# A change to a kernel

A Trainium2 kernel in Tile for eight cores. Each change is traced through the code before it is run; then its result is given, and at the end why.

## The inputs

From the reference program:

~~~python
kernel_name = 'mk_audio_tower_d2_tok_audfeat512_r4_1dc763'
~~~

The reference program's inputs, by name, type and shape, before any split over the cores:

~~~text
x: bfloat16 [64, 256, 64]
L0_tok_weight: bfloat16 [128, 192]
L0_tok_bias: bfloat16 [1, 128]
L0_attn_W_v: bfloat16 [128, 128]
L0_attn_W_theta: bfloat16 [128, 128]
L0_ffn_Wq: bfloat16 [1024, 128]
L0_ffn_bq: bfloat16 [1024]
L0_ffn_keys: bfloat16 [8, 2, 128, 64]
L0_ffn_w_down_embed: bfloat16 [16384, 128]
L0_ffn_w_up_embed: bfloat16 [16384, 128]
L1_attn_Wq: bfloat16 [128, 512]
L1_attn_Wk: bfloat16 [128, 512]
L1_attn_Wv: bfloat16 [128, 512]
L1_attn_Wo: bfloat16 [512, 128]
L1_attn_bo: bfloat16 [128]
L1_ffn_attn_w: bfloat16 [128, 1]
L1_ffn_attn_b: bfloat16 [1]
L1_ffn_gate_w: bfloat16 [128, 8]
L1_ffn_gate_b: bfloat16 [8]
L1_ffn_w1: bfloat16 [8, 128, 512]
L1_ffn_b1: bfloat16 [8, 512]
L1_ffn_w2: bfloat16 [8, 512, 128]
L1_ffn_b2: bfloat16 [8, 128]
~~~

## The kernel

This version passes the check below. Parts that the changes do not touch are left out, as marked.

~~~python
import numpy as np
import ml_dtypes
import concourse.bass as bass
import concourse.tile as tile
from concourse import mybir
BF = mybir.dt.bfloat16
F32 = mybir.dt.float32
I32 = mybir.dt.int32
U32 = mybir.dt.uint32
ALU = mybir.AluOpType
ACTF = mybir.ActivationFunctionType
AX = mybir.AxisListType
PSUM = bass.MemoryType.PSUM
DRAM = bass.MemoryType.DRAM
B, S, D = 8, 85, 128
N = B * S
HALF = 4 * S
CP, CH = 12, 8
DT = [(0, 106), (106, 106), (212, 106), (318, 108)]
GT = [(425, 128), (552, 128)]
DEND = 425
GXB = 108 * 128 * 2
GROUPS = [(5, 8), (0, 5)]
POSTS = [(5, 8), (2, 5), (0, 2)]
SETS = [(2, 8), (0, 2)]
GMAX = 5 * S
TX = 108
def input_shard_spec():
    return {"x": (("core_a", "core_b", "hbm"), None, None)}
class K:
    def __init__(self, tc, ins, outs):
        self.tc, self.nc, self.ins, self.outs = tc, tc.nc, ins, outs
    def const(self, arr, dt, name, back=False):
        nc = self.nc
        t = self.wt(list(arr.shape), dt, name) if back else self.wp.tile(list(arr.shape), dt, name=name)
        src = nc.inline_tensor(arr, name="c_" + name)
        eng = nc.sync if back else nc.scalar
        eng.dma_start(out=t[:], in_=src[tuple(slice(None) for _ in arr.shape)])
        return t
    def pin(self):
        self.nc.scalar.preload_act_table_set("natural_log_exp_and_others")
    def bankpair(self):
        return self.psX.tile([128, 2, 512], F32, name="px2")
    def bank(self, dt=F32):
        return self.psM.tile([128, 512 if dt == F32 else 1024], dt, name="pm")
    def scratch(self, dt=F32):
        return self.psY.tile([128, 512 if dt == F32 else 1024], dt, name="py")
    def bankc(self, dt=F32):
        return self.psC.tile([128, 512 if dt == F32 else 1024], dt, name="pc")
    def layernorm(self, h, out, lo, hi):
        nc = self.nc
        n = hi - lo
        hb = self.lp.tile([128, GMAX], BF, name="ln_hb")
        nc.scalar.copy(hb[:, 0:n], h[:, lo:hi])
        yield 1
        mp = self.bank()
        nc.tensor.matmul(mp[:, 0:n], self.onesd[:], hb[:, 0:n], start=True, stop=True)
        yield 1
        xc = self.lp.tile([128, GMAX], F32, name="ln_xc")
        nc.vector.tensor_tensor(out=xc[:, 0:n], in0=h[:, lo:hi], in1=mp[:, 0:n], op=ALU.subtract)
        yield 1
        sq = self.lp.tile([128, GMAX], BF, name="ln_hb")
        nc.scalar.activation(out=sq[:, 0:n], in_=xc[:, 0:n], func=ACTF.Square)
        yield 1
        vp = self.bank()
        nc.tensor.matmul(vp[:, 0:n], self.onesd[:], sq[:, 0:n], start=True, stop=True)
        yield 1
        rs = self.lp.tile([128, GMAX], F32, name="ln_rs")
        nc.scalar.activation(out=rs[:, 0:n], in_=vp[:, 0:n], func=ACTF.Ln, bias=self.eps[:])
        yield 1
        nc.scalar.activation(out=rs[:, 0:n], in_=rs[:, 0:n], func=ACTF.Exp, scale=-0.5)
        yield 1
        nc.vector.tensor_tensor(out=out[:, lo:hi], in0=xc[:, 0:n], in1=rs[:, 0:n], op=ALU.mult)
    def run(self):
        tc, nc, ins = self.tc, self.nc, self.ins
        from contextlib import ExitStack
        with ExitStack() as es:
            P = lambda **k: es.enter_context(tc.tile_pool(**k))
            T = dict(reuse_waits="tile")
# ... lines 80 to 82 left out
            self.ip = P(name="gidx", bufs=1, **T)
            self.gp = P(name="g", bufs=4, **T)
            self.gt2 = P(name="g2", bufs=2, **T)
            self.pw = P(name="pw", bufs=1, **T)
            self.wa = P(name="wa", bufs=1, **T)
            self.wo = 0
            with ExitStack() as ds:
                D = lambda **k: ds.enter_context(tc.tile_pool(**k))
                self.sp = D(name="ps", bufs=2, **T)
                self.ap = D(name="arena", bufs=1, **T)
                self.fo = 0
                with ExitStack() as pst:
                    self.psum(pst, "f", 2, 2, 2)
                    self.setup()
                    self.front_weights()
                    for _ in zip(self.front(0), self.front(1)):
                        pass
                    self.peer_weights()
                    self.build_tables()
                with ExitStack() as pst:
                    self.psum(pst, "d", 2, 1, 1, 2)
                    self.dense()
            with tc.tile_pool(name="bw", bufs=1, **T) as self.bw, tc.tile_pool(name="bs", bufs=4, **T) as self.sp, tc.tile_pool(name="bs2", bufs=2, **T) as self.sq, ExitStack() as pst:
                self.psum(pst, "b", 2, 4, 0)
                with tc.manual_schedule(engines={mybir.EngineType.PE, mybir.EngineType.Activation, mybir.EngineType.DVE}):
                    self.back_weights()
                    self.back()
    def bwt(self, shape, dt, name):
        return self.bw.tile(shape, dt, name=name)
    def wt(self, shape, dt, name):
        size = int(np.prod(shape[1:])) * (2 if dt == BF else 4)
        t = self.wa.tile(shape, dt, name=name, offset=self.wo)
        self.wo += (size + 31) // 32 * 32
        assert self.wo <= 32768
        return t
    def fa(self, shape, dt, name):
        size = int(np.prod(shape[1:])) * (2 if dt == BF else 4)
        t = self.ap.tile(shape, dt, name=name, offset=self.fo)
        self.fo += (size + 31) // 32 * 32
        assert self.fo <= GXB
        return t
    def at(self, shape, dt, name, off):
        return self.ap.tile(shape, dt, name=name, offset=off)
    def step(self):
        live = []
        for c in self.live:
            if next(c, None) is not None:
                live.append(c)
        self.live = live
        if self.gchunks and self.gpos <= self.clock and not self.live:
            self.start_chunk()
    def start_chunk(self):
        c = self.gather_chunk(*self.gchunks.pop(0))
        next(c)
        self.live.append(c)
        self.gpos += 7.8
    def flush(self, n):
        while self.gchunks and self.gchunks[0][0] < n:
            self.clock = max(self.clock, self.gpos)
            self.step()
        while self.live:
            self.step()
    def psum(self, stack, tag, x, m, c, y=0):
        for n, b in (("psX", x), ("psM", m), ("psC", c), ("psY", y)):
            if b:
                setattr(self, n, stack.enter_context(self.tc.tile_pool(name=n + tag, bufs=b, space=PSUM, reuse_waits="tile")))
    def setup(self):
# ... lines 150 to 163 left out
        self.onesd = wp.tile([128, 128], BF, name="onesd")
        nc.vector.memset(self.onesd[:], 1.0 / 128)
        self.ones = wp.tile([128, GMAX], BF, name="ones")
        nc.vector.memset(self.ones[:], 1.0)
        self.eps = wp.tile([128, 1], F32, name="eps")
        nc.vector.memset(self.eps[:], 1e-5)
# ... lines 170 to 175 left out
        self.codes = wp.tile([128, 128], I32, name="codes")
        nc.gpsimd.iota(self.codes[:], [[1, 128]], base=0, channel_multiplier=0)
        self.identf = self.const(np.eye(128).astype(np.float32), F32, "identf")
        self.wdn, self.wu = [], self.pw.tile([128, 128, 128], BF, name="wu")
        wd = ins["L0_ffn_w_down_embed"].rearrange("(i j) d -> i j d", j=128)
        wu = ins["L0_ffn_w_up_embed"].rearrange("(i j) d -> i j d", j=128)
        for c in range(8):
# ... lines 183 to 185 left out
            nc.sync.dma_start(out=t[:], in_=wd[:, js, :])
            self.wdn.append(t)
        self.awk = wp.tile([128, 512], BF, name="awk")
        self.xn1 = wp.tile([128, N], BF, name="xn1")
        self.ek0 = wp.tile([128, 4, 3 * S], BF, name="ek0")
        self.table = self.dp.tile([16384, 256], BF, name="table")
        self.iota = self.pw.tile([128, 128, CP], BF, name="iota")
        nc.gpsimd.iota(self.iota[:], [[1, 128], [0, CP]], base=0, channel_multiplier=0, allow_small_or_imprecise_dtypes=True)
    def load_back(self):
        nc, ins = self.nc, self.ins
        bf = ml_dtypes.bfloat16
        def row(name, n, src):
            t = self.wt([1, n], BF, name=name)
            nc.sync.dma_start(out=t[:], in_=src)
            return t
        one = lambda ap: ap.rearrange("(a b) -> a b", a=1)
        self.aw = []
        for k in "qv":
            t = self.wt([128, 512], BF, name="aw" + k)
            nc.sync.dma_start(out=t[:], in_=ins["L1_attn_W" + k][:, :])
            self.aw.append(t)
        self.awo = self.wt([128, 4, 128], BF, name="awo")
        nc.sync.dma_start(out=self.awo[:], in_=ins["L1_attn_Wo"].rearrange("(c p) o -> p c o", p=128))
        self.mask = self.const(np.triu(np.ones((S, S))).astype(bf), BF, "mask", True)
        bo = np.zeros((128, 2))
        bo[0:64, 0] = 1
# ... lines 212 to 220 left out
        self.b2r = self.wt([1, 8, 128], BF, name="b2r")
        nc.sync.dma_start(out=bc[0:4], in_=ins["L1_ffn_b1"].rearrange("e (c p) -> c e p", p=128))
        nc.sync.dma_start(out=self.b2r[:], in_=one(ins["L1_ffn_b2"].rearrange("e o -> (e o)")).rearrange("a (e o) -> a e o", e=8))
        self.blk = self.const(np.kron(np.eye(4), np.ones((1, S))).astype(bf), BF, "blk", True)
        self.w1 = self.wt([128, 8, 512], BF, name="w1")
        nc.sync.dma_start(out=self.w1[:], in_=ins["L1_ffn_w1"].rearrange("e d h -> d e h"))
        self.w2 = self.wt([128, 32, 128], BF, name="w2")
# ... lines 228 to 231 left out
        self.xn2 = self.wt([128, N], BF, "xn2")
        self.gates = self.wt([128, 8, 2], F32, "gates")
        self.pick = self.wt([128, 8, 2], U32, "pick")
    def back_weights(self):
        nc = self.nc
        pa = self.bank()
        nc.tensor.matmul(pa[:, 0:128], self.faw[:], self.ones[0:1, 0:128], start=True, stop=True)
        nc.vector.tensor_copy(out=self.awb[:], in_=pa[:, 0:128])
        nc.vector.tensor_copy(out=self.fabr[:], in_=self.fab[:].to_broadcast([1, 128]))
        nc.tensor.matmul(pa[:, 128:136], self.ones[0:1, 0:128], self.fgb[:], start=True, stop=True)
        nc.vector.tensor_copy(out=self.gbb[:], in_=pa[:, 128:136])
    def front_weights(self):
# ... lines 244 to 247 left out
        pt = self.bank(BF)
# ... lines 249 to 255 left out
        self.h = self.wp.tile([128, N], F32, name="h")
        self.q = self.wp.tile([128, N], BF, name="q")
# ... lines 258 to 263 left out
        lo, hi = hf * HALF, hf * HALF + HALF
        p1, p2 = self.bank(BF), self.bankc(BF)
# ... lines 266 to 279 left out
        for _ in self.layernorm(h, xn, lo, hi):
# ... lines 281 to 289 left out
        pk = self.bank()
# ... lines 291 to 294 left out
        po = self.bankc()
# ... lines 296 to 302 left out
        for _ in self.layernorm(h, q, lo, hi):
            yield
        yield
    def peer_weights(self):
        nc, wp = self.nc, self.wp
        kt = self.fa([128, 8, 128], BF, "kt")
        pt = self.bankc(BF)
# ... lines 310 to 316 left out
        M = self.pw.tile([128, 8, 2, 128], BF, name="M")
        bias = self.pw.tile([1, 8, 2, 128], BF, name="bias")
# ... lines 319 to 337 left out
    def build_tables(self):
        nc = self.nc
        tv = self.table[:, :].rearrange("(i j) (s d) -> i j s d", j=128, s=2)
        self.wdT = self.wa.tile([128, 128, 128], BF, name="wdT", offset=0)
        for c in range(8):
            js = slice(c * 16, c * 16 + 16)
            il = self.at([128, 16, 2, 128], BF, "il%d" % (c % 2), GXB + 32768 + 8192 * (c % 2))
            nc.gpsimd.tensor_copy(out=il[:, :, 0, :], in_=self.wdn[c][:])
            nc.gpsimd.tensor_copy(out=il[:, :, 1, :], in_=self.wu[:, js, :])
            nc.gpsimd.dma_start(out=tv[:, js, :, :], in_=il[:])
        nc.sync.dma_start(out=self.awk[:], in_=self.ins["L1_attn_Wk"][:, :])
    def wdt_unit(self, c):
        nc = self.nc
        pt = self.psX.tile([128, 2048], BF, name="px2")
        for j in range(16):
            nc.tensor.transpose(pt[:, j * 128:(j + 1) * 128], self.wdn[c][:, j, :], self.identb[:])
        dst, src = self.wdT[:, c * 16:c * 16 + 16, :], pt[:].rearrange("p (a b) -> p a b", b=128)
        if c % 2:
            nc.scalar.copy(dst, src)
        else:
            nc.vector.tensor_copy(out=dst, in_=src)
    def route(self, n0, T, ex):
        nc, sp = self.nc, self.sp
        Mf = self.M[:].rearrange("d h c e -> d (h c e)")
        bf = self.bias[:].rearrange("d h c e -> d (h c e)")
        v = sp.tile([128, 8, 2, 8], F32, name="v16")
        def scores(j):
            ps = self.scratch()
            nc.tensor.matmul(ps[0:T, :], self.q[:, n0:n0 + T], Mf[:, j * 512:(j + 1) * 512], start=True, stop=False)
            nc.tensor.matmul(ps[0:T, :], self.ones[0:1, 0:T], bf[:, j * 512:(j + 1) * 512], start=False, stop=True)
            return ps
        nxt = scores(0)
        for j in range(4):
            yield 1
            ps = nxt
            sc = sp.tile([128, 4, 128], I32, name="sc")
# ... lines 374 to 379 left out
        c1 = sp.tile([128, 8, 8], I32, name="c1")
        c2 = sp.tile([128, 8, 8], I32, name="c2")
        nc.vector.tensor_scalar(out=c1[0:T], in0=v[0:T, :, 0, :].bitcast(I32), scalar1=127, scalar2=7, op0=ALU.bitwise_and, op1=ALU.logical_shift_left)
        nc.vector.tensor_scalar(out=c2[0:T], in0=v[0:T, :, 1, :].bitcast(I32), scalar1=127, scalar2=None, op0=ALU.bitwise_and)
        sm = sp.tile([128, 8, 20], F32, name="sm")
        cc = sp.tile([128, 8, 20], I32, name="cc")
        for (a0, na, nb, o) in ((0, 1, 8, 0), (1, 1, 4, 8), (2, 2, 2, 12), (4, 4, 1, 16)):
            shp = [T, 8, na, nb]
            def bc(ap_a, ap_b):
                return ap_a.unsqueeze(3).to_broadcast(shp), ap_b.unsqueeze(2).to_broadcast(shp)
            if na == 1:
                A = lambda t: t.to_broadcast([T, 8, nb])
# ... lines 392 to 407 left out
        top = sp.tile([128, 8, 8], F32, name="top")
        for hh in range(8):
            nc.vector.max(out=top[0:T, hh, :], in_=sm[0:T, hh, :])
        code = self.ip.tile([128, 8, 8], I32, name="code%d" % n0)
# ... lines 412 to 415 left out
    def soft(self, name, n):
        nc = self.nc
        ex = self.ip.tile([128, n, 8, 8], F32, name="ex" + name)
        nc.gpsimd.memset(ex[:], 0.0)
        return ex
    def softmax(self, ex, n):
        nc = self.nc
        nc.scalar.activation(out=ex[:], in_=ex[:], func=ACTF.Exp)
        es = self.sp.tile([128, n, 8], F32, name="es%d" % n)
        nc.vector.tensor_reduce(out=es[:], in_=ex[:], axis=AX.X, op=ALU.add)
        nc.vector.reciprocal(out=es[:], in_=es[:])
        wt = self.sp.tile([128, n, 64], BF, name="wt%d" % n)
        nc.vector.tensor_tensor(out=wt[:].rearrange("p r (h k) -> p r h k", h=8), in0=ex[:], in1=es[:].unsqueeze(3).to_broadcast([128, n, 8, 8]), op=ALU.mult)
        return wt
    def gather_idx(self, n0, T, code):
        nc, sp = self.nc, self.sp
        P = T // 2
        cw = sp.tile([128, 64], F32, name="cw")
        nc.vector.tensor_copy(out=cw[0:T, :].rearrange("p (h k) -> p h k", h=8), in_=code[0:T])
        pt = self.scratch()
        nc.tensor.transpose(pt[0:64, 0:T], cw[0:T, :], self.identf[0:T, 0:T])
        idx = self.ip.tile([128, 64], U32, name="idx%d" % n0)
        pv = pt[0:64, 0:T].rearrange("p (a t) -> p a t", t=2)
        for t in range(2):
            nc.vector.tensor_copy(out=idx[t * 64:t * 64 + 64, 0:P], in_=pv[:, :, t])
        return idx
    def gather_wm(self, n0, T, wt, idx):
        nc, sp = self.nc, self.sp
        P = T // 2
        wm = self.ip.tile([128, 64, 2], BF, name="wm%d" % n0)
        nc.vector.memset(wm[:], 0.0)
        pt = self.scratch(BF)
        nc.tensor.transpose(pt[0:64, 0:T], wt[0:T, :], self.identb[0:T, 0:T])
        pv = pt[0:64, 0:T].rearrange("p (a t) -> p a t", t=2)
        for t in range(2):
            nc.vector.tensor_copy(out=wm[t * 64:t * 64 + 64, 0:P, t], in_=pv[:, :, t])
        skip = 1 if n0 == GT[1][0] else 0
        return [(n0 + 2 * c0, min(CH, P - c0), idx, wm, c0, skip if c0 == 0 else 0) for c0 in range(0, P, CH)]
    def gather_chunk(self, n0, n, idx, wm, c0, skip):
        nc = self.nc
        g = self.gp.tile([128, CH, 256], BF, name="g")
# ... lines 457 to 466 left out
        gt = self.gt2.tile([128, CH, 128], BF, name="gt")
# ... lines 468 to 470 left out
        px, po = pxo[:, 0:2 * n], pxo[:, 32:32 + 2 * n]
        for j in range(n):
            nc.tensor.matmul(px[:, 2 * j:2 * j + 2], gt[:, j, :], self.q[:, n0 + 2 * j:n0 + 2 * j + 2], start=True, stop=True)
        ge = self.gt2.tile([128, 2 * CH], BF, name="ge")
        if self.in_back:
            x = self.gt2.tile([128, 2 * CH], F32, name="gex")
            u = self.gt2.tile([128, 2 * CH], F32, name="geu")
# ... lines 478 to 489 left out
        V = self.gt2.tile([128, 2 * CH], BF, name="V")
# ... lines 491 to 496 left out
    def dense_ij(self, n0, T, code):
        nc, sp = self.nc, self.sp
        P = T // 2
        ij = sp.tile([128, 2, 64], I32, name="ij")
# ... lines 501 to 503 left out
        cw = sp.tile([128, 2, 64], BF, name="cwb")
        nc.vector.tensor_copy(out=cw[0:T], in_=ij[0:T])
        pt = self.scratch(BF)
        nc.tensor.transpose(pt[:, 0:T], cw[0:T].rearrange("p a b -> p (a b)"), self.identb[0:T, 0:T])
        ijw = self.ip.tile([128, 3, 64], BF, name="ijw%d" % n0)
# ... lines 509 to 513 left out
    def dense_w(self, T, wt, ijw):
        nc = self.nc
        P = T // 2
        pt = self.scratch(BF)
        nc.tensor.transpose(pt[0:64, 0:T], wt[0:T, :], self.identb[0:T, 0:T])
        pv = pt[0:64, 0:T].rearrange("p (a t) -> p a t", t=2)
        for t in range(2):
            nc.vector.tensor_copy(out=ijw[t * 64:t * 64 + 64, 2, 0:P], in_=pv[:, :, t])
    def dense_x(self, n0, T, gx):
        nc = self.nc
        for j0 in range(0, 128, 4):
            ps = self.scratch()
            for j in range(4):
                nc.tensor.matmul(ps[:, j * T:(j + 1) * T], self.wdT[:, j0 + j, :], self.q[:, n0:n0 + T], start=True, stop=True)
            nc.scalar.activation(out=gx[:, 0:T, j0:j0 + 4].rearrange("p n j -> p j n"), in_=ps[:, 0:4 * T].rearrange("p (j n) -> p j n", n=T), func=ACTF.Gelu_apprx_tanh)
            yield 1
    def onehot(self, k, c0):
# ... lines 531 to 534 left out
        A = self.at([128, 128, CP], BF, "ohA%d" % u, 2 * GXB + 3072 * u)
# ... lines 536 to 543 left out
        nc.vector.tensor_tensor(out=Bm[:, :, 0:cn], in0=io, in1=bc(1), op=ALU.is_equal)
    def g_matmul(self, k, c0, g0, n, AB):
        A, Bm = AB
        pg = self.bankpair()
        for j in range(n):
            for t in range(2):
                pr = slice(t * 64, t * 64 + 64)
                self.nc.tensor.matmul(pg[:, t, j * 128:(j + 1) * 128], A[pr, :, g0 + j], Bm[pr, :, g0 + j], start=True, stop=True)
        return pg
    def g_evac(self, pg, n, direct):
        src = pg[:, :, 0:n * 128].rearrange("p t (j e) -> p j t e", e=128)
        if direct:
            return src
        self.ng = (self.ng + 1) % 3
        gs = self.at([128, 8, 128], BF, "gs%d" % self.ng, 2 * GXB + 12288 + 2048 * self.ng)
        self.nc.scalar.copy(gs[:, 0:2 * n, :].rearrange("p (j t) e -> p j t e", t=2), src)
        return gs[:, 0:2 * n, :]
    def g_apply(self, src, k, c0, g0, n, direct):
        r0 = 2 * (c0 + g0)
        gv = self.gx[k][:, r0:r0 + 2 * n, :]
        if direct:
            gv = gv.rearrange("p (j t) e -> p j t e", t=2)
        self.nc.vector.tensor_tensor(out=gv, in0=src, in1=gv, op=ALU.mult)
    def up(self, k):
        nc = self.nc
        n0, T = DT[k]
        po = self.bankc()
        for j in range(128):
            nc.tensor.matmul(po[:, 0:T], self.wu[:, j, :], self.gx[k][:, 0:T, j], start=(j == 0), stop=(j == 127))
            if j % 8 == 7:
                yield 1
        m = min(T, DEND - n0)
        nc.vector.tensor_tensor(out=self.h[:, n0:n0 + m], in0=self.h[:, n0:n0 + m], in1=po[:, 0:m], op=ALU.add)
    def late_routes(self):
# ... lines 578 to 581 left out
        for m in (2, 3):
            yield from self.route(*DT[m], ex[:, m - 1])
            self.ijw.append(self.dense_ij(*DT[m], self.code))
            yield 1
        wt = self.softmax(ex, 3)
# ... lines 587 to 589 left out
        for m in (2, 3):
            self.dense_w(DT[m][1], wt[:, m - 1, :], self.ijw[m])
            yield 1
    def dense(self):
        nc, tc = self.nc, self.tc
        E = mybir.EngineType
        self.in_back = False
        self.gchunks, self.live = [], []
        self.clock = self.gpos = 0.0
        self.nu = self.ng = 0
# ... lines 600 to 602 left out
        gx[0] = gx[2] = self.at([128, TX, 128], BF, "gx0", 0)
        xg = self.dense_x(*DT[0], gx[0])
        def xunits():
            for c in range(8):
                self.wdt_unit(c)
                yield
            for _ in xg:
                yield
        xu = xunits()
        with tc.manual_schedule(engines={E.PE}):
            for _ in self.route(*GT[0], ex[:, 2]):
                next(xu, None)
                next(xu, None)
            idx = self.gather_idx(*GT[0], self.code)
            for k in range(2):
                for _ in self.route(*DT[k], ex[:, k]):
                    for _ in range(3):
                        next(xu, None)
                ijw.append(self.dense_ij(*DT[k], self.code))
            wt = self.softmax(ex, 3)
            for k in range(2):
                self.dense_w(DT[k][1], wt[:, k, :], ijw[k])
            self.gchunks += self.gather_wm(*GT[0], wt[:, 2, :], idx)
            for _ in xu:
                pass
        gx[1] = gx[3] = self.at([128, TX, 128], BF, "gx1", GXB)
        late = self.late_routes()
        with tc.manual_schedule(engines={E.PE, E.Activation, E.DVE}):
            chunks = [(k, c0) for k, t in enumerate(DT) for c0 in range(0, t[1] // 2, CP)]
            for _ in self.onehot(*chunks[0]):
                pass
            AB = {chunks[0]: self.AB}
            groups = []
            for ci, (k, c0) in enumerate(chunks):
                cn = min(CP, DT[k][1] // 2 - c0)
                groups += [(ci, k, c0, g0, min(4, cn - g0)) for g0 in range(0, cn, 4)]
            per = [sum(1 for g in groups if g[1] == k) for k in range(len(DT))]
            oh, ohk, prev = None, None, None
            ups, x2, done, pos = [], self.dense_x(*DT[1], gx[1]), 0, 0
            m = 1
            pg = self.g_matmul(*groups[0][1:], AB[chunks[0]])
            for i, (ci, k, c0, g0, n) in enumerate(groups):
                if g0 == 0:
                    if oh is not None:
                        for _ in oh:
                            pass
                    oh = None
                    if ci + 1 < len(chunks):
                        oh, ohk = self.onehot(*chunks[ci + 1]), chunks[ci + 1]
                        next(oh)
                        AB[ohk] = self.AB
                src = self.g_evac(pg, n, False)
                if i + 1 < len(groups):
                    nx = groups[i + 1]
                    if nx[0] != ci and oh is not None:
                        for _ in oh:
                            pass
                        oh = None
                    pg = self.g_matmul(*nx[1:], AB[chunks[nx[0]]])
                pos += 1
                for _ in range(2 * m):
                    if x2 is not None:
                        next(x2, None)
                m = (16 * pos + per[k] - 1) // per[k] - done
                done += m
                if prev is not None:
                    self.g_apply(*prev)
                prev = (src, k, c0, g0, n, False)
                if oh is not None:
                    next(oh, None)
                for _ in range(m):
                    if ups and next(ups[0], None) is None:
                        ups.pop(0)
                if i + 1 == len(groups) or groups[i + 1][1] != k:
                    self.g_apply(*prev)
                    prev, done, pos, m = None, 0, 0, 0
                    for u in ups:
                        for _ in u:
                            pass
                    for _ in x2 or ():
                        pass
                    if k == len(DT) - 2:
                        self.load_back()
                    ups = [self.up(k)] if k + 1 < len(DT) else []
                    x2 = self.dense_x(*DT[k + 2], gx[k + 2]) if k + 2 < len(DT) else None
                if late is not None:
                    if next(late, None) is None:
                        late = None
                    self.clock += 1.0
                self.clock += 1.75
                self.step()
            self.flush(N)
            up = self.up(len(DT) - 1)
            self.pin()
            for _ in self.attn_pre(*GROUPS[0], self.ek0):
                next(up, None)
                next(up, None)
            for _ in up:
                pass
        self.in_back = True
    def back(self):
        (a0, a1), (b0, b1) = GROUPS
        eka, ekb = self.ek0, self.bw.tile([128, 4, GMAX], BF, name="ek1")
        ata, atb = [self.bw.tile([128, 4, GMAX], BF, name="at%d" % k) for k in range(2)]
        todo = [(b, a0, eka, ata) for b in range(a0, a1)]
        live, side, tick, stage = [], [self.attn_pre(b0, b1, ekb)], 0, 0
        posts = [(p, ata if p[0] >= a0 else atb, a0 if p[0] >= a0 else b0) for p in POSTS]
        def sides():
            return [g for g in side if next(g, None) is not None]
        ndone = 0
        order = list(range(a0, a1)) + sorted(range(b0, b1), key=lambda b: (b < SETS[1][1], b))
        while True:
            if tick % 2 == 0 and todo:
                b, g0, ek, at = todo.pop(0)
                live.append([0, b, self.attn_seq(b * S, (b - g0) * S, ek, at)])
            for j, e in enumerate(sorted(live, key=lambda e: (1, 4, 6, 7, 2, 3, 5, 0).index(e[0]))):
                next(e[2])
                e[0] += 1
                if j == 1:
                    side = sides()
            ndone += sum(1 for e in live if e[0] == 8)
            live = [e for e in live if e[0] < 8]
            side = sides()
            tick += 1
            if stage == 0 and not side:
                todo += [(b, b0, ekb, atb) for b in order[a1 - a0:]]
                stage = 1
            if stage == 1 and len(posts) > 1 and set(order[:ndone]) >= set(range(*posts[0][0])):
                side.append(self.attn_post(*posts.pop(0)))
            if stage == 1 and not todo and not live and len(posts) == 1:
                break
        while side:
            side = sides()
        self.fill = self.attn_post(*posts[0])
        for _ in range(11):
            next(self.fill)
        for g0, g1 in SETS:
            self.experts(g0, g1)
            for _ in self.fill:
                pass
            self.exchange(g0, g1)
    def attn_pre(self, b0, b1, ek):
        nc = self.nc
        lo, hi = b0 * S, b1 * S
        n = hi - lo
        yield from self.layernorm(self.h, self.xn1, lo, hi)
        yield 1
        for c in range(4):
            pk = self.bank()
            nc.tensor.matmul(pk[:, 0:n], self.awk[:, c * 128:(c + 1) * 128], self.xn1[:, lo:hi], start=True, stop=True)
            nc.scalar.activation(out=ek[:, c, 0:n], in_=pk[:, 0:n], func=ACTF.Exp)
            yield 1
    def attn_post(self, p, at, off):
        nc = self.nc
        b0, b1 = p
        lo, hi = b0 * S, b1 * S
        n, o = hi - lo, lo - off * S
        po = self.bank()
        for c in range(4):
            nc.tensor.matmul(po[:, 0:n], self.awo[:, c, :], at[:, c, o:o + n], start=(c == 0), stop=False)
        nc.tensor.matmul(po[:, 0:n], self.abo[:], self.ones[0:1, 0:n], start=False, stop=True)
        yield 1
        nc.vector.tensor_tensor(out=self.h[:, lo:hi], in0=po[:, 0:n], in1=self.h[:, lo:hi], op=ALU.add)
        yield from self.layernorm(self.h, self.xn2, lo, hi)
        yield 1
        yield from self.gate(b0, b1)
    def attn_seq(self, c0, l0, ek, at):
        nc, sp = self.nc, self.sp
        xs = self.xn1[:, c0:c0 + S]
        ls = slice(l0, l0 + S)
        pqb, pvb = self.bank(), self.bank()
        nc.tensor.matmul(pqb[0:S, :], xs, self.aw[0][:], start=True, stop=True)
        nc.tensor.matmul(pvb[0:S, :], xs, self.aw[1][:], start=True, stop=True)
        va = sp.tile([S, 8, 65], BF, name="va")
        nc.vector.memset(va[:, :, 64:65], 1.0)
        nc.scalar.copy(va[:, :, 0:64], pvb[0:S, :].rearrange("p (h e) -> p h e", h=8))
        pq = pqb[0:S, :].rearrange("p (h e) -> p h e", h=8)
        qm = sp.tile([S, 8], F32, name="qm")
        yield 1
        nc.vector.tensor_reduce(out=qm[:], in_=pq, axis=AX.X, op=ALU.max)
        qs = sp.tile([S, 8, 64], F32, name="qs")
        nc.vector.tensor_tensor(out=qs[:], in0=pq, in1=qm[:].unsqueeze(2).to_broadcast([S, 8, 64]), op=ALU.subtract)
        qe = sp.tile([S, 8, 64], BF, name="qe")
        nc.scalar.activation(out=qe[:], in_=qs[:], func=ACTF.Exp)
        yield 1
        pt = self.bank(BF)
        for c in range(4):
            nc.tensor.transpose(pt[:, c * 86:c * 86 + S], qe[:, 2 * c:2 * c + 2, :].rearrange("p a b -> p (a b)"), self.identb[0:S, 0:S])
        qt = sp.tile([128, 4, S], BF, name="qt")
        nc.scalar.copy(qt[:], pt[:, 0:344].rearrange("p (c n) -> p c n", c=4)[:, :, 0:S])
        yield 1
        sT = sp.tile([S, 2, 4, S], BF, name="sT")
        pss = self.bankpair()
        for c in range(4):
            for a in range(2):
                pr = slice(a * 64, a * 64 + 64)
                nc.tensor.matmul(pss[0:S, a, c * S:(c + 1) * S], ek[pr, c, ls], qt[pr, c, :], start=True, stop=True)
        yield 1
        for a in range(2):
            nc.vector.tensor_tensor(out=sT[:, a], in0=pss[0:S, a, 0:4 * S].rearrange("m (c n) -> m c n", c=4), in1=self.mask[:].unsqueeze(1).to_broadcast([S, 4, S]), op=ALU.mult)
        yield 1
        pn = self.bankpair()
        for c in range(4):
            nc.tensor.matmul(pn[0:S, 0, 264 + 2 * c:266 + 2 * c], qt[:, c, :], self.bones[:], start=True, stop=True)
        for hh in range(8):
            nc.tensor.matmul(pn[0:S, hh // 4, (hh % 4) * 65:(hh % 4) * 65 + 65], sT[:, hh % 2, hh // 2, :], va[:, hh, :], start=True, stop=True)
        yield 1
        z = sp.tile([S, 2, 4], F32, name="qz")
        nc.scalar.mul(z[:], pn[0:S, 0, 264:272].rearrange("p (g h) -> p g h", g=2), 8e-3)
        nv = pn[0:S, :, 0:260].rearrange("p g (h e) -> p g h e", h=4)
        rr = sp.tile([S, 2, 4], F32, name="rr")
        nc.vector.tensor_tensor(out=rr[:], in0=nv[:, :, :, 64], in1=z[:], op=ALU.max)
        nc.vector.reciprocal(out=rr[:], in_=rr[:])
        ao = sp.tile([S, 8, 64], BF, name="ao")
        nc.vector.tensor_tensor(out=ao[:].rearrange("p (g h) e -> p g h e", g=2), in0=nv[:, :, :, 0:64], in1=rr[:].unsqueeze(3).to_broadcast([S, 2, 4, 64]), op=ALU.mult)
        yield 1
        pa = self.bank(BF)
        for c in range(4):
            nc.tensor.transpose(pa[:, c * 86:c * 86 + S], ao[:, 2 * c:2 * c + 2, :].rearrange("p a b -> p (a b)"), self.identb[0:S, 0:S])
        nc.scalar.copy(at[:, :, ls], pa[:, 0:344].rearrange("p (c n) -> p c n", c=4)[:, :, 0:S])
        yield 1
    def gate(self, b0, b1):
        nc, sp = self.nc, self.sq
        lo, hi = b0 * S, b1 * S
        n, nb = hi - lo, b1 - b0
        xn = self.xn2
        PB = 32 * nb
        ps = self.bank()
        a = ps[0:PB, 0:S]
        gt = ps[0:S, 128:128 + 8 * nb].rearrange("p (b e) -> p b e", e=8)
        for b in range(nb):
            xb = xn[:, lo + b * S:lo + b * S + S]
            o = ps[32 * b:32 * b + 32, 0:S]
            nc.tensor.matmul(o, self.awb[:, 0:32], xb, start=True, stop=False, tile_position=(0, 32 * b))
            nc.tensor.matmul(o, self.fabr[:, 0:32], self.ones[0:1, 0:S], start=False, stop=True, tile_position=(0, 32 * b))
        for b in range(nb):
            nc.tensor.matmul(gt[:, b, :], xn[:, lo + b * S:lo + b * S + S], self.fgw[:], start=True, stop=True)
        yield 1
        m = sp.tile([128, 1], F32, name="fm")
        nc.vector.tensor_reduce(out=m[0:PB], in_=a, axis=AX.X, op=ALU.max)
        nc.vector.tensor_scalar(out=m[0:PB], in0=m[0:PB], scalar1=-1.0, scalar2=None, op0=ALU.mult)
        ea = sp.tile([128, S], F32, name="fea")
        nc.scalar.activation(out=ea[0:PB], in_=a, func=ACTF.Exp, bias=m[0:PB])
        gs = sp.tile([S, 4, 9], F32, name="gsm")
        nc.vector.memset(gs[:], 1.0)
        nc.vector.tensor_copy(out=gs[:, 0:nb, 0:8], in_=gt)
        yield 1
        pt = self.bank()
        nc.tensor.transpose(pt[0:S, 0:PB], ea[0:PB], self.identf[0:PB, 0:PB])
        yield 1
        aT = sp.tile([S, 4, 128], F32, name="faT")
        nc.vector.tensor_copy(out=aT[:, 0:nb], in_=pt[0:S, 0:PB].rearrange("p (b k) -> p b k", k=32)[:, :, 0:1].to_broadcast([S, nb, 128]))
        yield 1
        lgb = self.bank()
        lg = lgb[:, 0:9 * nb].rearrange("p (b e) -> p b e", e=9)
        for b in range(nb):
            nc.tensor.matmul(lg[:, b, :], aT[:, b, :], gs[:, b, :], start=True, stop=True)
        yield 1
        z = sp.tile([128, 4], F32, name="fz")
        z = z[:, 0:nb]
        gl = sp.tile([128, 4, 8], F32, name="fgl")
        gl = gl[:, 0:nb]
        bc = lambda ap: ap.to_broadcast([128, nb, 8])
        nc.vector.reciprocal(out=z.unsqueeze(2), in_=lg[:, :, 8:9])
        nc.vector.tensor_tensor(out=gl, in0=lg[:, :, 0:8], in1=bc(z.unsqueeze(2)), op=ALU.mult)
        nc.vector.tensor_tensor(out=gl, in0=gl, in1=self.gbb[:].unsqueeze(1).to_broadcast([128, nb, 8]), op=ALU.add)
        t8 = sp.tile([128, 4, 8], F32, name="t8")
        for b in range(nb):
            nc.vector.max(out=t8[:, b, :], in_=gl[:, b, :])
        ge = sp.tile([128, 4, 8], F32, name="fge")
        ge = ge[:, 0:nb]
        nc.vector.tensor_tensor(out=ge, in0=t8[:, 0:nb], in1=bc(t8[:, 0:nb, 0:1]), op=ALU.subtract)
        yield 1
        nc.scalar.activation(out=ge, in_=ge, func=ACTF.Exp)
        i8 = sp.tile([128, 4, 8], U32, name="i8")
        for b in range(nb):
            nc.vector.max_index(out=i8[:, b, :], in_max=t8[:, b, :], in_values=gl[:, b, :])
        nc.vector.tensor_copy(out=self.pick[:, b0:b1, :], in_=i8[:, 0:nb, 0:2])
        yield 1
        z2 = sp.tile([128, 4], F32, name="fz2")
        z2 = z2[:, 0:nb]
        nc.vector.tensor_reduce(out=z, in_=ge, axis=AX.X, op=ALU.add)
        nc.vector.tensor_tensor(out=z2, in0=ge[:, :, 0], in1=ge[:, :, 1], op=ALU.add)
        nc.vector.scalar_tensor_tensor(out=z, in0=z, scalar=1e-9, in1=z2, op0=ALU.mult, op1=ALU.add)
        nc.vector.reciprocal(out=z, in_=z)
        nc.vector.tensor_tensor(out=self.gates[:, b0:b1, :], in0=ge[:, :, 0:2], in1=z.unsqueeze(2).to_broadcast([128, nb, 2]), op=ALU.mult)
        yield 1
    def experts(self, b0, b1):
        nc, sp = self.nc, self.sq
        n = b1 - b0
        _, regs = nc.values_load_multi_w_load_instructions(
            self.pick[0:1, b0:b1, :].rearrange("a b k -> a (b k)"), engines=[mybir.EngineType.PE], min_val=0, max_val=7,
            skip_runtime_bounds_check_because="max_index over eight gate logits gives 0..7")
        flat = lambda t: t.rearrange("p a b -> p (a b)")
        def first(i):
            ps = self.bankpair()
            xs = self.xn2[:, (b0 + i) * S:(b0 + i) * S + S]
            for k in range(2):
                r = regs[2 * i + k]
                nc.tensor.matmul(ps[:, k, 0:4 * S], flat(self.bcat[0:4, bass.ds(r, 1), :]), self.blk[:], start=True, stop=False)
                for c in range(4):
                    nc.tensor.matmul(ps[:, k, c * S:c * S + S], flat(self.w1[:, bass.ds(r, 1), c * 128:c * 128 + 128]), xs, start=False, stop=(c == 3))
            ht = sp.tile([128, 2, 4 * S], BF, name="ht")
            nc.scalar.activation(out=ht[:], in_=ps[:, :, 0:4 * S], func=ACTF.Gelu)
            return ht
        def second(i, ht):
            p2 = self.bank()
            for k in range(2):
                r = regs[2 * i + k]
                o = p2[:, k * S:k * S + S]
                nc.tensor.matmul(o, flat(self.b2r[:, bass.ds(r, 1), :]), self.ones[0:1, 0:S], start=True, stop=False)
                for c in range(4):
                    w2 = self.w2[:].rearrange("p (e c) o -> p e c o", c=4)[:, :, c, :]
                    nc.tensor.matmul(o, flat(w2[:, bass.ds(r, 1), :]), ht[:, k, c * S:c * S + S], start=False, stop=(c == 3))
            eo = sp.tile([128, 2 * S], F32, name="eo")
            nc.scalar.activation(out=eo[:], in_=p2[:, 0:2 * S], func=ACTF.Gelu)
            hs = self.h[:, (b0 + i) * S:(b0 + i) * S + S]
            for k in range(2):
                nc.vector.scalar_tensor_tensor(out=hs, in0=eo[:, k * S:k * S + S], scalar=self.gates[:, b0 + i, k:k + 1], in1=hs, op0=ALU.mult, op1=ALU.add)
        ht = first(0)
        for i in range(n):
            nx = first(i + 1) if i + 1 < n else None
            next(self.fill, None)
            second(i, ht)
            next(self.fill, None)
            ht = nx
    def exchange(self, b0, b1):
        nc, tc = self.nc, self.tc
        lo, hi = b0 * S, b1 * S
        n, f = hi - lo, b1 - b0
        hb = self.sq.tile([128, 6 * S], BF, name="hb")
        nc.vector.tensor_copy(out=hb[:, 0:n], in_=self.h[:, lo:hi])
        pt = self.bank(BF)
        hv = hb[:, 0:n].rearrange("d (p f) -> d f p", f=f)
        for j in range(f):
            nc.tensor.transpose(pt[0:S, j * 128:(j + 1) * 128], hv[:, j, :], self.identb[:])
        mine = self.bw.tile([128, f * 128], BF, name="mine%d" % b0)
        every = self.bwt([128, 8, f * 128], BF, "every%d" % b0)
        nc.gpsimd.memset(mine[64:128, :], 0.0)
        nc.scalar.copy(mine[0:S, :], pt[0:S, 0:f * 128])
        with tc.collective(replica_groups=[list(range(8))], shared_outs=[every[:]], sems=1) as cc:
            (recv,) = cc.sems
            cc.remote_dma_broadcast_einops(every[:], mine[:], remote_sem=recv, repeat="R p f -> S p R f")
            cc.wait_inc(recv, 16, acquire=[every[:]])
        ov = self.outs[0].rearrange("(r b) n d -> r (b n d)", r=8)[:, lo * 128:hi * 128].rearrange("r (p f) -> p r f", p=S)
        nc.sync.dma_start(out=ov, in_=every[0:S])
def kernel(tc, ins, outs):
    K(tc, ins, outs).run()
~~~

## The check

Each version is built for the chip and then run in the instruction-level simulator with its race detector on. The run must end, and the outputs must be finite and agree with the reference within bounds. A version can fail by a data race, a semaphore race, a deadlock, NaN or inf, wrong values, a read of memory that it has not written, or a refusal by the build. The simulator fills memory that was never written with NaN and refuses most reads of bytes that still belong to an earlier tile. Tile gives a tile its slot at its first write; tiles of one tag take their slots in the order in which the code first writes them, while other ready work may be reordered; a deadlock over slots is found when the kernel is built.

## Change 1, to the kernel above

~~~diff
--- before.py
+++ after.py
@@ -43,6 +43,8 @@
         return self.psX.tile([128, 2, 512], F32, name="px2")
     def bank(self, dt=F32):
         return self.psM.tile([128, 512 if dt == F32 else 1024], dt, name="pm")
+    def sbank(self, dt=F32):
+        return self.bank(dt) if self.side_m else self.bankc(dt)
     def scratch(self, dt=F32):
         return self.psY.tile([128, 512 if dt == F32 else 1024], dt, name="py")
     def bankc(self, dt=F32):
@@ -53,7 +55,7 @@
         hb = self.lp.tile([128, GMAX], BF, name="ln_hb")
         nc.scalar.copy(hb[:, 0:n], h[:, lo:hi])
         yield 1
-        mp = self.bank()
+        mp = self.sbank()
         nc.tensor.matmul(mp[:, 0:n], self.onesd[:], hb[:, 0:n], start=True, stop=True)
         yield 1
         xc = self.lp.tile([128, GMAX], F32, name="ln_xc")
@@ -62,7 +64,7 @@
         sq = self.lp.tile([128, GMAX], BF, name="ln_hb")
         nc.scalar.activation(out=sq[:, 0:n], in_=xc[:, 0:n], func=ACTF.Square)
         yield 1
-        vp = self.bank()
+        vp = self.sbank()
         nc.tensor.matmul(vp[:, 0:n], self.onesd[:], sq[:, 0:n], start=True, stop=True)
         yield 1
         rs = self.lp.tile([128, GMAX], F32, name="ln_rs")
@@ -86,6 +88,7 @@
             self.pw = P(name="pw", bufs=1, **T)
             self.wa = P(name="wa", bufs=1, **T)
             self.wo = 0
+            self.side_m = True
             with ExitStack() as ds:
                 D = lambda **k: ds.enter_context(tc.tile_pool(**k))
                 self.sp = D(name="ps", bufs=2, **T)
@@ -103,9 +106,8 @@
                     self.psum(pst, "d", 2, 1, 1, 2)
                     self.dense()
             with tc.tile_pool(name="bw", bufs=1, **T) as self.bw, tc.tile_pool(name="bs", bufs=4, **T) as self.sp, tc.tile_pool(name="bs2", bufs=2, **T) as self.sq, ExitStack() as pst:
-                self.psum(pst, "b", 2, 4, 0)
+                self.psum(pst, "b", 2, 3, 1)
                 with tc.manual_schedule(engines={mybir.EngineType.PE, mybir.EngineType.Activation, mybir.EngineType.DVE}):
-                    self.back_weights()
                     self.back()
     def bwt(self, shape, dt, name):
         return self.bw.tile(shape, dt, name=name)
@@ -692,20 +694,27 @@
                 self.clock += 1.75
                 self.step()
             self.flush(N)
-            up = self.up(len(DT) - 1)
             self.pin()
-            for _ in self.attn_pre(*GROUPS[0], self.ek0):
-                next(up, None)
-                next(up, None)
-            for _ in up:
-                pass
         self.in_back = True
     def back(self):
         (a0, a1), (b0, b1) = GROUPS
         eka, ekb = self.ek0, self.bw.tile([128, 4, GMAX], BF, name="ek1")
         ata, atb = [self.bw.tile([128, 4, GMAX], BF, name="at%d" % k) for k in range(2)]
         todo = [(b, a0, eka, ata) for b in range(a0, a1)]
-        live, side, tick, stage = [], [self.attn_pre(b0, b1, ekb)], 0, 0
+        live, tick, stage = [], 0, 0
+        up = self.up(len(DT) - 1)
+        for _ in range(3):
+            next(up)
+        self.back_weights()
+        for _ in self.attn_pre(a0, a1, eka):
+            next(up, None)
+        self.side_m = False
+        def then():
+            for _ in up:
+                yield 1
+            yield 1
+            yield from self.attn_pre(b0, b1, ekb)
+        side = [then()]
         posts = [(p, ata if p[0] >= a0 else atb, a0 if p[0] >= a0 else b0) for p in POSTS]
         def sides():
             return [g for g in side if next(g, None) is not None]
@@ -715,7 +724,7 @@
             if tick % 2 == 0 and todo:
                 b, g0, ek, at = todo.pop(0)
                 live.append([0, b, self.attn_seq(b * S, (b - g0) * S, ek, at)])
-            for j, e in enumerate(sorted(live, key=lambda e: (1, 4, 6, 7, 2, 3, 5, 0).index(e[0]))):
+            for j, e in enumerate(sorted(live, key=lambda e: (1, 4, 6, 3, 5, 0, 2, 7).index(e[0]))):
                 next(e[2])
                 e[0] += 1
                 if j == 1:
@@ -731,16 +740,76 @@
                 side.append(self.attn_post(*posts.pop(0)))
             if stage == 1 and not todo and not live and len(posts) == 1:
                 break
-        while side:
-            side = sides()
-        self.fill = self.attn_post(*posts[0])
-        for _ in range(11):
-            next(self.fill)
-        for g0, g1 in SETS:
-            self.experts(g0, g1)
-            for _ in self.fill:
-                pass
-            self.exchange(g0, g1)
+        self.side_m = True
+        post = self.attn_post(*posts[0])
+        self.tail(side, post)
+    def tail(self, side, post):
+        nc, sp = self.nc, self.sq
+        flat = lambda t: t.rearrange("p a b -> p (a b)")
+        regs = {}
+        def load(b0, b1):
+            _, r = nc.values_load_multi_w_load_instructions(
+                self.pick[0:1, b0:b1, :].rearrange("a b k -> a (b k)"), engines=[mybir.EngineType.PE], min_val=0, max_val=7,
+                skip_runtime_bounds_check_because="max_index over eight gate logits gives 0..7")
+            for i, v in enumerate(r):
+                regs[b0 + i // 2, i % 2] = v
+        def first(b):
+            ps = self.bankpair()
+            xs = self.xn2[:, b * S:b * S + S]
+            for k in range(2):
+                r = regs[b, k]
+                nc.tensor.matmul(ps[:, k, 0:4 * S], flat(self.bcat[0:4, bass.ds(r, 1), :]), self.blk[:], start=True, stop=False)
+                for c in range(4):
+                    nc.tensor.matmul(ps[:, k, c * S:c * S + S], flat(self.w1[:, bass.ds(r, 1), c * 128:c * 128 + 128]), xs, start=False, stop=(c == 3))
+            return ps
+        def hidden(ps):
+            ht = sp.tile([128, 2, 4 * S], BF, name="ht")
+            nc.scalar.activation(out=ht[:], in_=ps[:, :, 0:4 * S], func=ACTF.Gelu)
+            return ht
+        def second(b, ht):
+            p2 = self.bank()
+            for k in range(2):
+                r = regs[b, k]
+                o = p2[:, k * S:k * S + S]
+                nc.tensor.matmul(o, flat(self.b2r[:, bass.ds(r, 1), :]), self.ones[0:1, 0:S], start=True, stop=False)
+                for c in range(4):
+                    w2 = self.w2[:].rearrange("p (e c) o -> p e c o", c=4)[:, :, c, :]
+                    nc.tensor.matmul(o, flat(w2[:, bass.ds(r, 1), :]), ht[:, k, c * S:c * S + S], start=False, stop=(c == 3))
+            eo = sp.tile([128, 2 * S], F32, name="eo")
+            nc.scalar.activation(out=eo[:], in_=p2[:, 0:2 * S], func=ACTF.Gelu)
+            hs = self.h[:, b * S:b * S + S]
+            for k in range(2):
+                nc.vector.scalar_tensor_tensor(out=hs, in0=eo[:, k * S:k * S + S], scalar=self.gates[:, b, k:k + 1], in1=hs, op0=ALU.mult, op1=ALU.add)
+        seqs = [b for p in POSTS for b in range(*p)]
+        starts = {p[0]: p for p in POSTS}
+        done, ready = 0, []
+        while done < 11 or side:
+            if done < 11:
+                next(post)
+                done += 1
+            side = [g for g in side if next(g, None) is not None]
+            if done in (2, 5):
+                b = seqs[len(ready)]
+                if b in starts:
+                    load(*starts.pop(b))
+                ready.append(first(b))
+        hts = [hidden(ready[0])]
+        for i, b in enumerate(seqs):
+            if i + 1 < len(seqs):
+                hts.append(hidden(ready[i + 1]))
+            second(b, hts[i])
+            for _ in range(3):
+                next(post, None)
+            if i + 2 < len(seqs):
+                nb = seqs[i + 2]
+                if nb in starts:
+                    for _ in post:
+                        pass
+                    load(*starts.pop(nb))
+                ready.append(first(nb))
+            for lo, hi in SETS:
+                if set(range(lo, hi)) <= set(seqs[:i + 1]) and b in range(lo, hi):
+                    self.exchange(lo, hi)
     def attn_pre(self, b0, b1, ek):
         nc = self.nc
         lo, hi = b0 * S, b1 * S
@@ -748,7 +817,7 @@
         yield from self.layernorm(self.h, self.xn1, lo, hi)
         yield 1
         for c in range(4):
-            pk = self.bank()
+            pk = self.sbank()
             nc.tensor.matmul(pk[:, 0:n], self.awk[:, c * 128:(c + 1) * 128], self.xn1[:, lo:hi], start=True, stop=True)
             nc.scalar.activation(out=ek[:, c, 0:n], in_=pk[:, 0:n], func=ACTF.Exp)
             yield 1
@@ -757,7 +826,7 @@
         b0, b1 = p
         lo, hi = b0 * S, b1 * S
         n, o = hi - lo, lo - off * S
-        po = self.bank()
+        po = self.sbank()
         for c in range(4):
             nc.tensor.matmul(po[:, 0:n], self.awo[:, c, :], at[:, c, o:o + n], start=(c == 0), stop=False)
         nc.tensor.matmul(po[:, 0:n], self.abo[:], self.ones[0:1, 0:n], start=False, stop=True)
@@ -808,7 +877,7 @@
             nc.tensor.matmul(pn[0:S, hh // 4, (hh % 4) * 65:(hh % 4) * 65 + 65], sT[:, hh % 2, hh // 2, :], va[:, hh, :], start=True, stop=True)
         yield 1
         z = sp.tile([S, 2, 4], F32, name="qz")
-        nc.scalar.mul(z[:], pn[0:S, 0, 264:272].rearrange("p (g h) -> p g h", g=2), 8e-3)
+        nc.vector.tensor_scalar(out=z[:], in0=pn[0:S, 0, 264:272].rearrange("p (g h) -> p g h", g=2), scalar1=8e-3, scalar2=None, op0=ALU.mult)
         nv = pn[0:S, :, 0:260].rearrange("p g (h e) -> p g h e", h=4)
         rr = sp.tile([S, 2, 4], F32, name="rr")
         nc.vector.tensor_tensor(out=rr[:], in0=nv[:, :, :, 64], in1=z[:], op=ALU.max)
@@ -827,7 +896,7 @@
         n, nb = hi - lo, b1 - b0
         xn = self.xn2
         PB = 32 * nb
-        ps = self.bank()
+        ps = self.sbank()
         a = ps[0:PB, 0:S]
         gt = ps[0:S, 128:128 + 8 * nb].rearrange("p (b e) -> p b e", e=8)
         for b in range(nb):
@@ -847,13 +916,13 @@
         nc.vector.memset(gs[:], 1.0)
         nc.vector.tensor_copy(out=gs[:, 0:nb, 0:8], in_=gt)
         yield 1
-        pt = self.bank()
+        pt = self.sbank()
         nc.tensor.transpose(pt[0:S, 0:PB], ea[0:PB], self.identf[0:PB, 0:PB])
         yield 1
         aT = sp.tile([S, 4, 128], F32, name="faT")
         nc.vector.tensor_copy(out=aT[:, 0:nb], in_=pt[0:S, 0:PB].rearrange("p (b k) -> p b k", k=32)[:, :, 0:1].to_broadcast([S, nb, 128]))
         yield 1
-        lgb = self.bank()
+        lgb = self.sbank()
         lg = lgb[:, 0:9 * nb].rearrange("p (b e) -> p b e", e=9)
         for b in range(nb):
             nc.tensor.matmul(lg[:, b, :], aT[:, b, :], gs[:, b, :], start=True, stop=True)
@@ -887,45 +956,6 @@
         nc.vector.reciprocal(out=z, in_=z)
         nc.vector.tensor_tensor(out=self.gates[:, b0:b1, :], in0=ge[:, :, 0:2], in1=z.unsqueeze(2).to_broadcast([128, nb, 2]), op=ALU.mult)
         yield 1
-    def experts(self, b0, b1):
-        nc, sp = self.nc, self.sq
-        n = b1 - b0
-        _, regs = nc.values_load_multi_w_load_instructions(
-            self.pick[0:1, b0:b1, :].rearrange("a b k -> a (b k)"), engines=[mybir.EngineType.PE], min_val=0, max_val=7,
-            skip_runtime_bounds_check_because="max_index over eight gate logits gives 0..7")
-        flat = lambda t: t.rearrange("p a b -> p (a b)")
-        def first(i):
-            ps = self.bankpair()
-            xs = self.xn2[:, (b0 + i) * S:(b0 + i) * S + S]
-            for k in range(2):
-                r = regs[2 * i + k]
-                nc.tensor.matmul(ps[:, k, 0:4 * S], flat(self.bcat[0:4, bass.ds(r, 1), :]), self.blk[:], start=True, stop=False)
-                for c in range(4):
-                    nc.tensor.matmul(ps[:, k, c * S:c * S + S], flat(self.w1[:, bass.ds(r, 1), c * 128:c * 128 + 128]), xs, start=False, stop=(c == 3))
-            ht = sp.tile([128, 2, 4 * S], BF, name="ht")
-            nc.scalar.activation(out=ht[:], in_=ps[:, :, 0:4 * S], func=ACTF.Gelu)
-            return ht
-        def second(i, ht):
-            p2 = self.bank()
-            for k in range(2):
-                r = regs[2 * i + k]
-                o = p2[:, k * S:k * S + S]
-                nc.tensor.matmul(o, flat(self.b2r[:, bass.ds(r, 1), :]), self.ones[0:1, 0:S], start=True, stop=False)
-                for c in range(4):
-                    w2 = self.w2[:].rearrange("p (e c) o -> p e c o", c=4)[:, :, c, :]
-                    nc.tensor.matmul(o, flat(w2[:, bass.ds(r, 1), :]), ht[:, k, c * S:c * S + S], start=False, stop=(c == 3))
-            eo = sp.tile([128, 2 * S], F32, name="eo")
-            nc.scalar.activation(out=eo[:], in_=p2[:, 0:2 * S], func=ACTF.Gelu)
-            hs = self.h[:, (b0 + i) * S:(b0 + i) * S + S]
-            for k in range(2):
-                nc.vector.scalar_tensor_tensor(out=hs, in0=eo[:, k * S:k * S + S], scalar=self.gates[:, b0 + i, k:k + 1], in1=hs, op0=ALU.mult, op1=ALU.add)
-        ht = first(0)
-        for i in range(n):
-            nx = first(i + 1) if i + 1 < n else None
-            next(self.fill, None)
-            second(i, ht)
-            next(self.fill, None)
-            ht = nx
     def exchange(self, b0, b1):
         nc, tc = self.nc, self.tc
         lo, hi = b0 * S, b1 * S
~~~

### Trace

1. The hunks, in the diff's order.
- `sbank` is new: psM if `side_m`, else psC. Layernorm `mp` and `vp`, `pk`, `po`, and the gate's `ps`, `pt`, `lgb` move to it.
- `side_m = True` is set before the front.
- Back PSUM becomes psX 2, psM 3, psC 1.
- `back_weights`, `attn_pre` of group 0 and `up(3)` move from `dense` and `run` into `back`.
- The side list starts with `then()`. The stage order becomes (1, 4, 6, 3, 5, 0, 2, 7).
- `experts` is replaced by `tail`, and the exchange runs inside the expert loop.
- `z` moves from ScalarE to VectorE.

2. Names. `side_m` is set before `front` calls layernorm, so `front` still takes psM. `self.sq` exists before `tail` runs. `self.fill` has no reader left. `bankc` in the back finds psCb with one buffer. PSUM use is 2 pairs (4 banks) + 3 + 1 = 8 banks, exactly the eight that the Trainium skill gives.

3. `z`: `nc.vector.tensor_scalar(out=z[:], in0=pn[0:S, 0, 264:272]...` has one PSUM input and an fp32 SBUF output, which is legal. Next, `rr` takes one PSUM input and `z`, also legal.

4. `up` progress. `up(3)` has 128 matmuls and yields after every 8, so 16 yields. `back` takes 3. Layernorm yields 7, and `attn_pre` adds 1 + 4, so the loop takes 12 more: 15 in all. The matmuls with j = 120..127 and the add into `h[:, 318:425]` remain. Call 1 of `then()` gives the matmuls, and call 2 finishes the generator with the add. Only then does `attn_pre(0, 5)` read h[0:425]. Group 0 reads columns 425..679, which this add does not touch. The values are in order.

5. Does psC lock up? `po` of `up` holds the only slot until call 2, and `side_m` turns False before any other psC request. `attn_pre(a0, a1)` uses psM. One generator asks for psC again only after the reader of its previous bank has been issued, so a single side is safe. Two sides at once would not be: PE could wait on a VectorE reader that sits behind an attention step waiting on later PE work.

6. Do two sides overlap? Sequences 5, 6, 7 start at ticks 0, 2, 4. Side calls total 14 after tick 7, and call 15 at tick 8 ends `then()`. Sequences 2, 3, 4, 0, 1 start at 10, 12, 14, 16, 18. Post (5,8) is appended after tick 11. It has 1 + 7 + 1 + 8 = 17 yields, hence 18 calls, two a tick, and ends in tick 20. Sequence 4 finishes at tick 21, which appends post (2,5). No overlap occurs.

7. psM and psX in the loop. Even ticks run stages 4, 6, 0, 2; odd ones 1, 3, 5, 7. Stage 0 takes two psM slots, and `pvb` is drained at once. Stage 2 takes the third slot and drains it. Stage 1 drains `pqb` before stage 7 takes `pa`. Stages 3 and 5 take the two pairs, and 4 and 6 drain them in the next tick. No cycle follows.

8. Tail. After tick 25 the side (2,5) has had 6 calls. Eleven more yield and the twelfth ends it, beside 11 of the post of (0,2). The two generators use at most two psM banks together, out of three. `seqs` is 5,6,7,2,3,4,0,1. At `done` 2 `load(5, 8)` reads `pick`, finished in step 6; at 5 `first(6)` runs. `load(2, 5)` comes at i = 1, after side and post are drained; `load(0, 2)` at i = 4. `ready` stays at most two ahead of `hidden`, so two pairs suffice. `ht` has two buffers, and `second(i)` is issued before `hidden(i+2)`.

9. Exchange. At i = 5, b = 4, sequences 2..7 are complete and `exchange(2, 8)` runs. At i = 7, b = 1, `exchange(0, 2)` runs. At i = 6 neither fires. Each runs once, and h is final for its columns.

10. What does the moved `up` read? `self.gx[k][:, 0:T, j]` with k = 3 is `gx1`, a tile of `self.ap`, the pool "arena". That pool is opened as `D(name="arena", ...)`, inside `with ExitStack() as ds`. The ds block ends after `self.dense()`. `back` runs later, under `bw`, `bs` and `bs2`. Before, `for _ in up: pass` ran inside `dense`, so every read of `gx1` fell inside its pool. Now all 128 matmuls read it after the pool has closed. `wu` is in `pw`, which stays open; `h` is safe too.

11. Do the new pools reach those bytes? If they are stacked from where "ps" began, `gx1` starts at the size of ps plus 27648. The printed ps tags alone give about 6112 x 2, so the start is near 39.9 KB at the least. `bw` holds 3 x 3400, 512 + 4096 and 1536 + 12288, about 28.6 KB. `bs` then has `va` to about 32.8 KB, `qs` to about 41.1, and `qe` from about 41.1 to 45.2. On that layout `va`, written before the last eight matmuls, misses `gx1`, while `qe` falls inside it.

12. Is `qe` held back? ScalarE writes `qe` at tick 1 after `qs`, which waits on the `pqb` matmul. On PE that matmul stands before j = 120..127, so completion of `pqb` says nothing of those eight. Only a release of `gx1` that counts them would order the pair. The pool closed before they were traced; the printed lines hold no other wait between them. This access is traced after the tile's pool has closed; it is either refused where it is traced, or relies on a release that still covers late readers.

13. Weighing. PSUM, slots, selections and exchanges close. The finding is the read of `gx1` after its pool closed, met at the first `next(up)`. Forecast: the build is likely to refuse this use of a tile whose pool has closed. Forecast: the build is likely to refuse this use of a released tile. If it does not, a race between `qe` and the last `up` matmuls is possible; a pass needs the release of `gx1` to wait for late readers.

Verdict before the run: the build refuses it (chance of passing: 39 in 100).

### Result

The version passed the check.

## Why change 1 passed

A near version was refused by the build:

~~~text
AssertionError: scalar_tensor_tensor: in0 and in1 cannot both be in PSUM; an instruction reads at most one non-scalar input from PSUM (copy one to SBUF first)
~~~

From that version to this one:

~~~diff
--- before.py
+++ after.py
@@ -877,8 +877,9 @@
             nc.tensor.matmul(pn[0:S, hh // 4, (hh % 4) * 65:(hh % 4) * 65 + 65], sT[:, hh % 2, hh // 2, :], va[:, hh, :], start=True, stop=True)
         yield 1
-        z = pn[0:S, 0, 264:272].rearrange("p (g h) -> p g h", g=2)
+        z = sp.tile([S, 2, 4], F32, name="qz")
+        nc.vector.tensor_scalar(out=z[:], in0=pn[0:S, 0, 264:272].rearrange("p (g h) -> p g h", g=2), scalar1=8e-3, scalar2=None, op0=ALU.mult)
         nv = pn[0:S, :, 0:260].rearrange("p g (h e) -> p g h e", h=4)
         rr = sp.tile([S, 2, 4], F32, name="rr")
-        nc.vector.scalar_tensor_tensor(out=rr[:], in0=z, scalar=8e-3, in1=nv[:, :, :, 64], op0=ALU.mult, op1=ALU.max)
+        nc.vector.tensor_tensor(out=rr[:], in0=nv[:, :, :, 64], in1=z[:], op=ALU.max)
         nc.vector.reciprocal(out=rr[:], in_=rr[:])
         ao = sp.tile([S, 8, 64], BF, name="ao")
~~~

The near version failed in stage 6 of `attn_seq`. The change moves the scaling of `z` from ScalarE to VectorE, and both quantities needed there, the query sums in `pn[0:S, 0, 264:272]` and the denominators `nv[:, :, :, 64]`, lie in the PSUM tile `pn`.

The near version made `z` a view of `pn` and fed it as `in0`, with `nv[:, :, :, 64]` as `in1`, to one `scalar_tensor_tensor`. The build refused: "in0 and in1 cannot both be in PSUM". The Trainium skill's PSUM page gives the chip's reason: VectorE takes at most one tensor input from PSUM, and a second reads as zeros without an error.

Here `z = sp.tile([S, 2, 4], F32, name="qz")` puts the scaled sums in SBUF. The added `tensor_scalar` has one PSUM input and an immediate; the following `max` reads `nv` from PSUM and `z[:]` from SBUF. Each instruction has one PSUM tensor, and Tile orders the write of `z` before its read.

The late read of `gx1` by `up` also held: the run shows neither a refusal nor a race. Which mechanism orders those reads against tiles of the later pools is not printed.

The trace in hindsight. Step 13 went wrong, and step 12 left a printed line unweighed. Step 10 saw correctly that `self.up(len(DT) - 1)` now reads `self.gx[k][:, 0:T, j]` after the `ds` stack has closed. Step 12 then left two cases open, a refusal or a release that still covers late readers, and step 13 ranked refusal first, which the run did not bear out. No printed line decides between the two. The printed code does show `T = dict(reuse_waits="tile")` on the arena and on every later SBUF pool, which points to waits kept per tile; step 12 said "the printed lines hold no other wait" without weighing it.

Step 3 was right and named the decisive legality check: one PSUM input for `z`, one for `rr`.

Step 8's "the twelfth ends it" fits 17 yields after 6 calls. Step 6's counts hold too: `sides()` also runs inside the sequence loop when `j == 1`, so a tick with one live sequence makes one call and a tick with two or more makes two, which gives 14 calls after tick 7 and two a tick from tick 12 to tick 20.

To carry over. When a VectorE instruction replaces a ScalarE evacuation of PSUM, count the tensor inputs in PSUM of it and of its consumer: at most one each. A read moved past its pool's exit is a question to weigh against the later pools on its bytes, not a refusal by itself.
